# A change to a kernel

A Trainium2 kernel in Tile. Each change is traced through the code before it is run; then its result is given, and at the end why.

## The inputs

From the reference program:

~~~python
kernel_name = 'mk_adj_preln_d4_adj_64_f64ac3'
~~~

The reference program's inputs, by name, type and shape:

~~~text
x: float32 [16, 1024, 64]
adj: float32 [16, 1024, 1024]
nodemask: bool [16, 1024]
L0_gnn_W1: float32 [64, 64]
L0_gnn_b1: float32 [64]
L0_gnn_W2: float32 [64, 64]
L0_gnn_b2: float32 [64]
L0_gnn_W_ih: float32 [192, 64]
L0_gnn_b_ih: float32 [192]
L0_gnn_W_hh: float32 [192, 64]
L0_gnn_b_hh: float32 [192]
L1_gnn_kernel: float32 [64, 64]
L2_gnn_W1: float32 [64, 128]
L2_gnn_b1: float32 [128]
L2_gnn_W2: float32 [128, 64]
L2_gnn_b2: float32 [64]
~~~

## The kernel

This version passes the check below. Parts that the changes do not touch are left out, as marked.

~~~python
from contextlib import ExitStack
import concourse.bass as bass
import concourse.tile as tile
from concourse import mybir
from concourse.bass import ds
from concourse.masks import make_identity
from concourse._compat import with_exitstack
F32 = mybir.dt.float32
F16 = mybir.dt.float16
BF16 = mybir.dt.bfloat16
I32 = mybir.dt.int32
U8 = mybir.dt.uint8
AF = mybir.ActivationFunctionType
ALU = mybir.AluOpType
AX = mybir.AxisListType
P = 128
EPS = 1e-5
STRIP = 1
DEPTH = 5
# ... lines 20 to 27 left out
CODE = 8388608.0
NBITS = 1024.0
HEAVY = (
# ... lines 31 to 35 left out
    (88, 40, 15, 16, 12, 15),
)
# ... lines 38 to 46 stand in the diff
for _ts, _k in LIGHT:
    for _t in _ts:
        OFFS[_t] = sum(k for ts, k in LIGHT for t in ts if t < _t)
NLIGHT = sum(k * len(ts) for ts, k in LIGHT)
SEG_A, SEG_B, SEG_C = 26, 14, 16
CODES = {t: 8 * r for t, r in ROUNDS.items()}
COFF = {t: sum(CODES[q] for q in CODES if q < t) for t in CODES}
NCODES = sum(CODES.values())
NCX = 5 + 2 * P
USED = {1: 13, 2: 10, 3: 9, 4: 7, 5: 6, 6: 5, 7: 4}
NETS = (
# ... lines 58 to 61 left out
def odd_even_layers(n_keys):
    n = 1
    while n < n_keys:
        n *= 2
    layers, p = [], 1
    while p < n:
# ... lines 68 to 108 left out
        out, before = [], [a[:] for a in alive]
# ... lines 110 to 157 left out
class Order:
# ... lines 159 to 174 left out
    def after(self, engine, x):
        return self.ready.get(x, 0.0) + (0.27 if engine == "P" else 0.1 if engine == "T" else 0.035)
# ... lines 177 to 222 left out
class Pool:
    def __init__(self, pool, order, bufs):
        self.pool, self.order, self.bufs = pool, order, bufs
    def tile(self, shape, dtype, name, tag=None, bufs=None):
        kw = {} if bufs is None else {"bufs": bufs}
        if tag is not None:
            kw["tag"] = tag
        x = self.pool.tile(shape, dtype, name=name, **kw)
        slots = self.order.slots.setdefault((id(self), tag or name), [])
        n = bufs or self.bufs
        if len(slots) >= n:
            self.order.follows[x.tensor.name] = slots[-n]
        slots.append(x.tensor.name)
        return x
# ... lines 237 to 250 left out
    def close(self, x):
        self.order.open.remove(x.tensor.name)
# ... lines 253 to 339 left out
):
    nc = tc.nc
    B, N, H = x.shape
    NT = N // P
# ... lines 344 to 346 left out
    const = ctx.enter_context(tc.tile_pool(name="const", bufs=1))
    dram = ctx.enter_context(tc.tile_pool(name="dram", bufs=1, space=bass.MemoryType.DRAM))
    ident = const.tile([P, P], F32, name="ident")
# ... lines 350 to 413 left out
    def bias(i):
# ... lines 415 to 419 left out
    def lists_for_all():
        order = Order()
        V, A, T = Engine(nc.vector, "V", order), Engine(nc.scalar, "A", order), Engine(nc.tensor, "T", order)
        G_, S_ = Engine(nc.gpsimd, "P", order), Engine(nc.sync, "S", order)
        def pool(name, bufs, **kw):
            return Pool(main.enter_context(tc.tile_pool(name=name, bufs=bufs, **kw)), order, bufs)
        lc, st = pool("lc", 1), pool("st", DEPTH)
        ap_, wp, qp = pool("ap", 1), pool("wp", 1), pool("qp", 1)
        ps1 = pool("ps1", 4, space=bass.MemoryType.PSUM)
        ps2 = pool("ps2", 2, space=bass.MemoryType.PSUM)
        def bank(dtype=F32):
            return ps1.take([P, 512 * 4 // mybir.dt.size(dtype)], dtype, "bank")
# ... lines 432 to 506 left out
        back23 = lc.tile([P, 1], F32, name="back23")
# ... lines 508 to 516 left out
        NW = NLIGHT + NTOP
        kid = lc.tile([P, NW], F32, name="kid")
        for ts, k in LIGHT:
            o = OFFS[ts[0]]
            nc.gpsimd.iota(
                kid[:, o : o + k * len(ts)].rearrange("p (a k) -> p a k", k=k), [[0, len(ts)], [1, k]],
                base=0, channel_multiplier=0, allow_small_or_imprecise_dtypes=True,
            )
        nc.gpsimd.iota(kid[:, NLIGHT:NW], [[1, NTOP]], base=0, channel_multiplier=0, allow_small_or_imprecise_dtypes=True)
        wts = lc.tile([P, 3], F32, name="wts")
        for i in range(3):
            nc.vector.memset(wts[:, i : i + 1], QWEIGHTS[i])
        cap = lc.tile([P, NT], F32, name="cap")
        row = lc.tile([P, 1], F32, name="row")
        nc.gpsimd.iota(row, [[1, 1]], base=0, channel_multiplier=1, allow_small_or_imprecise_dtypes=True)
        step = lc.tile([P, 1], F32, name="step")
        nc.vector.memset(cap[:, 0:1], float(HEAVY[0][5]))
        for c, e in zip(HEAVY, HEAVY[1:]):
            nc.vector.tensor_scalar(step, row, float(e[0]), float(e[5] - c[5]), ALU.is_ge, ALU.mult)
            nc.vector.tensor_add(cap[:, 0:1], cap[:, 0:1], step)
        for t in range(1, NT):
            nc.vector.memset(cap[:, t : t + 1], float(USED[t] - 1))
        endm = lc.tile([P, 32], F16, name="endm")
        nc.vector.memset(endm, 0.0)
# ... lines 541 to 553 stand in the diff
                "adjT": dram.tile([N, N], F32, name=f"adjT{i}"),
            }
            D.append(d)
        fill_weights(wp)
        for d in D:
            nc.gpsimd.dma_start(d["tab"][0:1, :], pad[0:1, 0:H])
            if NFLAT > NLIST:
                nc.gpsimd.dma_start(d["idx"][:, NLIST:NFLAT], endm[96:98, 0 : NFLAT - NLIST])
        nets = [in_two_buffers([USED[t] for t in ts], kept, moves) for ts, kept, moves in NETS]
        net16, at16, _ = in_two_buffers((16,), (16,), NET16)
        assert len(set(at16)) == 1
        assert not any(any(at[: kept[0]]) for (_, kept, _), (_, at, _) in zip(NETS, nets))
        def rounds(n, dst, vals, scratch, parts=P):
            for r in range(n):
                V.max(dst[0:parts, 8 * r : 8 * r + 8], vals[0:parts])
                yield ("V",)
                if r < n - 1:
                    V.match_replace(
                        scratch[0:parts], dst[0:parts, 8 * r : 8 * r + 8], vals[0:parts], 0.0
                    )
                    vals = scratch
        def load(b, S):
            d = D[b % DEPTH]
            nm8 = ap_.tile([P, NT], U8, name="nm8", bufs=2)
            S_.dma_start(nm8, nodemask[b])
            S["nm8"] = nm8
            strip = None
            for t in range(NT):
                yield after(f"a{b}.{t}")
# ... lines 583 to 586 left out
                for m in range(0, NT, 4):
                    yield "T", a
                    pt = yield from bank()
# ... lines 590 to 608 left out
        def fetch(b, S):
# ... lines 610 to 613 left out
        def codes(b, S):
            S["cx"] = cx = ap_.tile([P, NT, NCX], F16, name="cx", bufs=2)
# ... lines 616 to 642 left out
        def ranks(b, S):
            yield after(f"code{b}")
            cx, deg = S["cx"], S["deg"]
# ... lines 646 to 649 left out
            V.tensor_copy(cx[:, :, 3], deg)
            V.tensor_copy(cx[:, :, 4], nm)
# ... lines 652 to 656 left out
            pdr = yield from bank(F16)
# ... lines 658 to 661 left out
            ps1.close(pdr)
# ... lines 663 to 666 left out
                    kb[:, t * P : (t + 1) * P], sel[:, t * P : (t + 1) * P], drT, start=True, stop=True
                )
# ... lines 669 to 675 stand in the diff
            ps2.close(kb)
            yield "V", sg
            S["posi"] = posi = st.tile([P, NT], I32, name="posi")
# ... lines 679 to 681 left out
            if b:
                yield after(f"masked{b - 1}")
            S["oh"] = oh = ap_.tile([P, NT, N], F16, name="oh")
# ... lines 685 to 691 stand in the diff
                yield "T", oh, cx
                pb = yield from permuted(oh, cx, (r,), NCX)
                yield "A", pb
                A.activation(info[:, r, :], pb[:, 0:5], AF.Copy, scale=0.125)
                A.copy(k01[:, r, :], pb[:, 5 : 5 + P])
                A.activation(cnt[:, r, :], pb[:, 5 + P : NCX], AF.Copy, scale=0.125)
                ps1.close(pb)
        def permuted(oh, cx, rs, w):
            pb = yield from bank()
            for i, r in enumerate(rs):
                o = pb[:, i * w : (i + 1) * w]
                T.matmul(o, ckl, ckey[:, 0:w], start=True, stop=False)
                for t in range(NT):
                    T.matmul(
# ... lines 706 to 712 stand in the diff
            raw = I32
            yield "V", info
            inf = info[:, 0:2, :]
            half_i = ap_.tile([P, 2], I32, name="half_i", bufs=2)
# ... lines 717 to 746 left out
                    )
                    yield ("V",)
# ... lines 749 to 755 stand in the diff
                    )
            yield ("V",)
# ... lines 758 to 761 left out
            def of8(c):
                return c[:, None, :].to_broadcast([P, 4, 8])
            def of4(v):
                return v[:, :, None].to_broadcast([P, 4, 8])
            y4 = ap_.tile([P, 4, 8], F32, name="y4", bufs=2)
            V.tensor_tensor(y4.bitcast(raw), of4(at4[:, 2]).bitcast(raw), of8(dpow).bitcast(raw), ALU.bitwise_and)
# ... lines 768 to 773 left out
            c4 = ap_.tile([P, 4, 8], F32, name="c4", bufs=2)
            V.tensor_tensor_scan(
                c4.rearrange("p a k -> p (a k)"), first8.rearrange("p a k -> p (a k)"),
# ... lines 777 to 779 left out
            V.tensor_tensor(c4, c4, of4(r4), ALU.is_equal)
            yield ("V",)
            V.tensor_mul(c4, c4, f4)
            yield ("V",)
            V.tensor_mul(y4, y4, c4)
            yield ("V",)
            cut = ap_.tile([P, 4], F32, name="cut", bufs=2)
            V.reduce_max(cut, y4, AX.X)
            yield ("V",)
            V.tensor_mul(c4, c4, of8(neg8))
            yield ("V",)
# ... lines 791 to 798 stand in the diff
                yield ("V",)
            pbs = []
            for i in range(2):
                q = yield from bank()
                pbs.append(q)
                T.matmul(q, ckl, cmask, start=True, stop=False)
# ... lines 805 to 811 stand in the diff
                        T.matmul(
                            pbs[n // 4][:, n % 4 * P : (n % 4 + 1) * P], oc[:, n * P : (n + 1) * P], E[:, t, :],
# ... lines 814 to 838 stand in the diff
                pb = yield from permuted(oh, cx, rs, w)
                yield "A", pb
                v = pb[:, 0 : len(rs) * w].rearrange("p (r c) -> p r c", c=w)
                A.copy(keys[:, rs[0] : rs[-1] + 1, :], v[:, :, 5:w])
                if rs[0]:
                    A.activation(info[:, rs[0] : rs[-1] + 1, :], v[:, :, 0:5], AF.Copy, scale=0.125)
                ps1.close(pb)
                if rs[0] == 0:
                    yield "V", keys, own
                    k2 = keys[:, 0:2, :]
                    V.tensor_tensor(k2.bitcast(raw), k2.bitcast(raw), own.bitcast(raw), ALU.bitwise_and)
                    yield ("V",)
# ... lines 851 to 870 stand in the diff
            yield ("V",)
            fl = ap_.tile([P, 10], F32, name="fl", bufs=2)
# ... lines 873 to 878 stand in the diff
            mh = ap_.tile([P, 256], F32, name="mh", tag="mk", bufs=1)
            yield from rounds(4, KH, ch, mh)
# ... lines 881 to 883 left out
            yield "V", sg2
            V.tensor_tensor(
                sg2.bitcast(raw), sg2.bitcast(raw),
                spow[:, :, None].to_broadcast([P, 2, P]).bitcast(raw), ALU.bitwise_and,
            )
            yield ("V",)
# ... lines 890 to 895 stand in the diff
            LB = ap_.tile([P, SEG_C], F16, name="LB", bufs=2)
            mra = ap_.tile([P, P], F16, name="mra", bufs=2)
            yield from rounds(2, LB, sc[:, 1, :], mra)
            yield "S", LB
            S_.dma_start(d["cl"][0:8, :].rearrange("r (s k) -> (r s) k", s=8), LA[64:128, 0:SEG_C])
            S_.dma_start(d["cl"][8:16, :].rearrange("r (s k) -> (r s) k", s=8), LB[0:64])
            cl = ap_.tile([16, 8 * SEG_C], F16, name="cl", bufs=2)
            yield "S", d["cl"]
            S_.dma_start(cl, d["cl"][:, :])
            cs = ap_.tile([P, 3], F32, name="cs", bufs=2)
            for i, v in enumerate((LA, LB, LH)):
                ja = ap_.tile([P, 32], F16, name="ja", bufs=1)
# ... lines 908 to 918 stand in the diff
                T.matmul(pl[:, 0:1], bsel[:, i, :], c16[:, i : i + 1], start=i == 0, stop=i == 1)
            m0 = ap_.tile([P, 1], F32, name="m0", bufs=2)
# ... lines 921 to 923 left out
            ps1.close(pl)
            cd = ap_.tile([P, 8 * NCODES], F32, name="cd", bufs=1)
            yield from decoded(cd, KL, NCODES)
# ... lines 927 to 929 left out
            yield from rounds(7, LC, cl, mrc, 16)
# ... lines 931 to 933 left out
            V.reduce_max(fl[:, 8:9], fe, AX.X)
# ... lines 935 to 937 left out
            base = 0
            for ci, (r0, nr, k, _, _, _) in enumerate(HEAVY):
                o = d["idx"][:, base : base + nr // 2 * k].rearrange("h (a k) -> a h k", k=k)
# ... lines 941 to 986 left out
            ps1.close(pih)
# ... lines 988 to 991 left out
            mx = ap_.tile([P, NW], F32, name="mx")
            for ts, k in LIGHT:
                o, n = OFFS[ts[0]], len(ts)
                g = mm[:, ts[0] : ts[-1] + 1]
                V.reduce_sum(g, nz[:, o : o + k * n].rearrange("p (a k) -> p a k", k=k), AX.X)
                yield ("V",)
                V.tensor_copy(
                    mx[:, o : o + k * n].rearrange("p (a k) -> p a k", k=k), g[:, :, None].to_broadcast([P, n, k])
# ... lines 1000 to 1003 left out
            V.reduce_max(flags[:, b : b + 1], fl, AX.X)
            yield ("V",)
            V.tensor_copy(mx[:, NLIGHT:NW], m0.to_broadcast([P, NTOP]))
# ... lines 1007 to 1013 stand in the diff
            A.activation(u, u, AF.Abs)
            for i in range(3):
                A.activation(
                    u[:, i, :], u[:, i, :], AF.Relu, bias=wts[:, i : i + 1], scale=-QWEIGHTS[i]
                )
            yield "V", u
            V.tensor_add(u[:, 0, :], u[:, 0, :], u[:, 1, :])
            yield ("V",)
# ... lines 1022 to 1037 stand in the diff
            V.reduce_sum(s, X, AX.X)
            V.tensor_scalar(s, s, -1.0 / H, None, ALU.mult)
            xc = wp.tile([P, NT, H], F32, name="ln_xc", tag="t2" + who, bufs=2)
            V.tensor_add(xc, X, over_h(s))
# ... lines 1042 to 1046 left out
            V.reduce_sum(v, sq, AX.X)
            yield "A", v
            A.activation(v, v, AF.Sqrt, bias=eps, scale=1.0 / H)
            yield "V", v
            V.reciprocal(v, v)
            if h is None:
# ... lines 1053 to 1057 left out
        def transposed(h, dst):
            for i in range(NH):
                yield "T", h
                pt = yield from bank()
# ... lines 1062 to 1066 left out
        def back(srcT):
            yield "T", srcT
            pa = yield from bank()
# ... lines 1070 to 1079 left out
            order.stages.insert(0, [f"stream{b}.{k}", tiles(), "S", (), None])
            return ams
        def propagated(b, h, k, ams, own=False):
# ... lines 1083 to 1085 left out
            for m in range(NT):
# ... lines 1087 to 1089 left out
                for i in range(NH):
                    sl = slice(i * 512, (i + 1) * 512)
                    T.matmul(
                        pm[i][0:nf], h[:, m, :], am[:, sl], start=(m == 0), stop=(m == NT - 1 and not own)
                    )
                wp.close(am)
            if own:
                for m in range(NT):
                    o = pm[m // 4][0:H, m % 4 * P : (m % 4 + 1) * P]
                    T.matmul(o, h[:, m, :], ident, start=False, stop=(m % 4 == 3))
            return big
        def evicted(pm, dst, func=AF.Copy, bias=0.0):
            for i in range(NH):
                q = pm[i] if isinstance(pm, list) else pm[:, i * 512 : (i + 1) * 512]
                yield "A", q
                A.activation(dst[:, i * 512 : (i + 1) * 512], q[0 : dst.shape[0], :], func, bias=bias)
                if isinstance(pm, list):
                    ps1.close(q)
            if not isinstance(pm, list):
                ps2.close(pm)
        def product(w, xT):
            pm = []
            for i in range(NH):
                q = yield from bank()
                T.matmul(q[0 : w.shape[1]], w, xT[:, i * 512 : (i + 1) * 512], start=True, stop=True)
                pm.append(q)
            return pm
        def dense01(b, S):
            X = wp.tile([P, NT, H], F32, name="X", bufs=2)
            S_.dma_start(X, x[b].rearrange("(t p) h -> p t h", p=P))
            h = yield from layernorm_relu(X)
            cat = wp.tile([P, N], F32, name="cat")
            yield from transposed(h, cat[0:H, :])
            yield "T", cat
# ... lines 1124 to 1127 left out
            p2 = yield from bank()
            T.matmul(p2, *bias(0), start=True, stop=False)
# ... lines 1130 to 1135 left out
            ps1.close(p2)
            pm = yield from propagated(b, m2x, 0, ams)
            yield "A", pm
            A.copy(m1T[H : H + 1, :], pm[H : H + 1, :])
            yield from evicted(pm, cat[H:P], AF.Relu)
            yield "T", m1T
            pr = yield from bank()
# ... lines 1143 to 1195 left out
            pa = yield from back(g1[0:H])
# ... lines 1197 to 1211 left out
        def gather_heavy(b, S):
# ... lines 1213 to 1215 left out
            S["hb"] = hb = [qp.tile([P, NSLOT], F32, name="hb0", bufs=2), None]
            base = 0
# ... lines 1218 to 1228 left out
            for c in range(NCOL + late):
# ... lines 1230 to 1238 left out
                if c % 4 == 0:
                    pt = yield from bank()
# ... lines 1241 to 1268 left out
        if True:
# ... lines 1270 to 1274 left out
            def merges(bufs, cur, width, p, unit, low=0):
                src, dst = bufs[cur], bufs[1 - cur]
# ... lines 1277 to 1314 left out
                while k >= 1:
                    src, dst = bufs[cur], bufs[1 - cur]
# ... lines 1317 to 1325 left out
        def network(plan, view, each=2):
            k = 0
            for step in plan:
                if step is None:
                    yield ("V",)
                    continue
                op, bi, bj, ob, i, dist, stp, nr, ln, c = step
                o = i if op == "min" else i + dist
                V.tensor_tensor(
                    view(ob, o, stp, nr, ln, c), view(bi, i, stp, nr, ln, c), view(bj, i + dist, stp, nr, ln, c),
# ... lines 1336 to 1338 left out
                if k % each == 0:
                    yield ("V",)
# ... lines 1341 to 1349 stand in the diff
                v = hb[bf]
                ap = [list(q) for q in v.ap]
                return bass.AP(
                    tensor=v.tensor, offset=v.offset + first,
                    ap=[ap[0], [16, NSLOT // 16], [stp, nr], [1, ln]],
# ... lines 1355 to 1357 left out
            ends = {16: cur}
            while p < 256:
                ns = [(n, c[3] == 2 * p and 2 * c[4] <= c[3]) for n, c in zip(sizes, HEAVY) if c[3] >= 2 * p]
                low = sum(n for n, half in ns if half)
# ... lines 1362 to 1386 stand in the diff
            ts, fills = NETS[g][0], nets[g][2]
            for q in range(len(ts)):
                for k, _, _, ln in strided_runs(sorted(k for f, k, t in fills if f == bf and t == q)):
                    A.copy(
                        x.rearrange("p (k w) -> p k w", w=len(ts) * H)[:, k : k + ln, q * H : (q + 1) * H],
                        pad[:, 0:H][:, None, :].to_broadcast([P, ln, H]),
                    )
        def gather_light(b, S, g):
            ts = NETS[g][0]
            n, width = USED[ts[0]], len(ts) * H
            S["s", g] = s = qp.tile([P, n * width], F32, name=f"s{g}", bufs=LIGHTBUFS[g])
            far(s, g, 0)
            yield "P", D[b % DEPTH]["tab"], S["idxL"]
            keys = s.rearrange("p (k w) -> p k w", w=width)
            for q, t in enumerate(ts):
                at = slice(q * H, (q + 1) * H)
                for j in range(USED[t]):
                    gather(b, keys[:, j, at], S["idxL"][:, OFFS[t] + j : OFFS[t] + j + 1])
                    yield ("P",)
        def sort_light(b, S, g):
            ts, kept, _ = NETS[g]
            n, width = USED[ts[0]], len(ts) * H
            plan = nets[g][0]
            bufs = [S["s", g], qp.tile([P, n * width], F32, name=f"o{g}", tag="other")]
            far(bufs[1], g, 1)
            def view(bf, first, stp, nr, ln, c):
                v = bufs[bf]
                ap = [list(q) for q in v.ap]
                inner = [[1, ln * width]] if c == len(ts) else [[width, ln], [1, c * H]]
                return bass.AP(
                    tensor=v.tensor, offset=v.offset + first * width, ap=[ap[0], [stp * width, nr]] + inner
                )
            yield from network(plan, view)
        def sum_light(b, S, g):
            d = D[b % DEPTH]
            ts, kept, _ = NETS[g]
            width = len(ts) * H
            keys = S["s", g].rearrange("p (k w) -> p k w", w=width)
            for k in range(kept[0]):
                yield "A", S["s", g], S["wl"]
                for q, t in enumerate(ts):
# ... lines 1428 to 1452 stand in the diff
            nm, rs = S["nm"], S["rs"]
            X = wp.tile([P, NT, H], F32, name="Xr")
            S_.dma_start(X, d["x1"].rearrange("(t p) h -> p t h", p=P))
            h2 = wp.tile([P, NT, H], F32, name="h2r")
            S_.dma_start(h2, d["tab"][1 : N + 1, :].rearrange("(t p) h -> p t h", p=P))
# ... lines 1458 to 1488 left out
            pa = yield from back(g3[0:H])
# ... lines 1490 to 1497 left out
            V.tensor_add(res, X, u3)
            yield "S", res
            S_.dma_start(out[b].rearrange("(t p) h -> p t h", p=P), res)
        def after(*names):
            return lambda: all(n in order.done for n in names)
        def loads(b, S):
            if b:
                yield after(f"load{b - 1}")
            if b >= DEPTH:
                yield after(f"rear{b - DEPTH}")
            yield from load(b, S)
        def fetching(b, S):
            if b:
                yield after(f"fetch{b - 1}")
            yield from fetch(b, S)
        def coding(b, S):
            if b:
                yield after(f"code{b - 1}")
            if b >= 2:
                yield after(f"masked{b - 2}")
# ... lines 1518 to 1527 stand in the diff
        def middle(b, S):
            if b:
                yield after(f"mid{b - 1}")
            yield after(f"load{b}")
            yield from dense01(b, S)
        def gathers(b, S):
            yield after(f"list{b}", f"mid{b}")
# ... lines 1535 to 1541 stand in the diff
                if b >= LIGHTBUFS[g]:
                    yield after(f"sum{b - LIGHTBUFS[g]}.{g}")
                yield from gather_light(b, S, g)
                yield f"gl{b}.{g}"
        def sorts(b, S):
            if b:
                yield after(f"sort{b - 1}")
            yield after(f"gh{b}")
# ... lines 1550 to 1558 stand in the diff
                yield from sum_light(b, S, g)
                yield f"sum{b}.{g}"
# ... lines 1561 to 1576 stand in the diff
        pf = ps1.tile([P, 512], F32, "bank", tag="bank0", bufs=1)
        nc.vector.tensor_scalar(flags, flags, 0.0, None, ALU.is_gt)
# ... lines 1579 to 1581 left out
        nc.vector.reduce_sum(tot, pf[0:1, 0:B], AX.X)
# ... lines 1583 to 1585 left out
    flag_d = dram.tile([B, 1], I32, name="flag_d")
    nc.sync.dma_start(flag_d.rearrange("b o -> o b"), flag_i[:, 0:B])
    state = ctx.enter_context(tc.tile_pool(name="state", bufs=1))
    ones_n = state.tile([P, N], BF16, name="ones_n")
    nc.vector.memset(ones_n, 1.0)
    ps1 = ctx.enter_context(tc.tile_pool(name="ps1", bufs=2, space=bass.MemoryType.PSUM))
    ps2 = ctx.enter_context(tc.tile_pool(name="ps2", bufs=3, space=bass.MemoryType.PSUM))
    def bank(dtype=F32):
        return ps1.tile([P, 512 * 4 // mybir.dt.size(dtype)], dtype, name="bank", tag="bank")
# ... lines 1595 to 1598 left out
    def one_graph(b):
        X = state.tile([P, NT, H], F32, name="X")
# ... lines 1601 to 1609 left out
        with tc.tile_pool(name="mask", bufs=1) as mp:
            nb = mp.tile([P, NT, N], BF16, name="nb")
            rank = mp.tile([P, NT, N], F16, name="rank")
            for t in range(NT):
# ... lines 1614 to 1617 left out
                pt = bank2()
# ... lines 1619 to 1638 left out
            cut = mp.tile([P, 2, NT], F32, name="cut")
# ... lines 1640 to 1674 left out
        with tc.tile_pool(name="work", bufs=1) as wp:
# ... lines 1676 to 1690 left out
            def transposed(h, dst):
                pt = bank2()
# ... lines 1693 to 1695 left out
            def aggregate(src):
                pa = bank()
# ... lines 1698 to 1766 left out
            pa = aggregate(tr)
# ... lines 1768 to 1777 left out
            while k <= N:
                j = k // 2
                while j >= 1:
                    src, dst = srt
                    if k == N and j == 1:
                        dst = last[:, 1 : N + 1]
# ... lines 1784 to 1805 left out
            with tc.tile_pool(name="chan", bufs=2) as cp:
# ... lines 1807 to 1855 left out
            pa = aggregate(h)
# ... lines 1857 to 1873 left out
_OUT = ((16, 1024, 64), "float32")
# ... lines 1875 to 1879 left out
):
# ... lines 1881 to 1905 left out
    for name, v in ins.items():
        v = _np.ascontiguousarray(v)
        arrays[f"in_{name}_dram"] = v
        args.append(nc.dram_tensor(f"in_{name}_dram", v.shape, mybir.dt.from_np(v.dtype), kind="ExternalInput").ap())
    args.append(nc.dram_tensor("out_dram", _OUT[0], mybir.dt.from_np(_np.dtype(_OUT[1])), kind="ExternalOutput").ap())
# ... lines 1911 to 1914 left out
~~~

## The check

Each version is built for the chip and then run in the instruction-level simulator with its race detector on. The run must end, and the outputs must be finite and agree with the reference within bounds. A version can fail by a data race, a semaphore race, a deadlock, NaN or inf, wrong values, a read of memory that it has not written, or a refusal by the build. The simulator fills memory that was never written with NaN and refuses most reads of bytes that still belong to an earlier tile. Tile gives a tile its slot at its first write; tiles of one tag take their slots in the order in which the code first writes them, while other ready work may be reordered; a deadlock over slots is found when the kernel is built.

## Change 1, to the kernel above

~~~diff
--- before.py
+++ after.py
@@ -38,9 +38,14 @@
 NLIST = sum(c[1] // 2 * c[2] for c in HEAVY)
 NFLAT = -(-NLIST // P) * P
 NSLOT = sum(c[1] // 2 * c[3] for c in HEAVY)
-NKEEP = sum(c[1] // 2 * c[4] for c in HEAVY)
 NCOL = NFLAT // P
 NTOP = max(c[4] for c in HEAVY)
+PLACES = [s // 2 if 2 * q <= s else s for _, _, _, s, q, _ in HEAVY]
+CHUNKS = []
+for _c, (_q, (_, _nr, _, _, _, _)) in enumerate(zip(PLACES, HEAVY)):
+    _n, _f = _nr // 2, P // _q
+    CHUNKS += [(_c, _a, min(_f, _n - _a)) for _a in range(0, _n, _f)]
+NCHUNK = len(CHUNKS)
 LIGHT = (((1,), 16), ((2, 3), 10), ((4, 5, 6, 7), 8))
 ROUNDS = {1: 2, 2: 2, 3: 1, 4: 1, 5: 1, 6: 1, 7: 1}
 OFFS = {}
@@ -541,13 +546,26 @@
         nc.vector.memset(endm[0:32, SEG_A : SEG_A + 1], 1.0)
         nc.vector.memset(endm[32:64, SEG_B : SEG_B + 1], 1.0)
         nc.vector.memset(endm[64:128, SEG_C - 1 : SEG_C], 1.0)
+        marks = {}
+        for q in sorted(set(PLACES)):
+            marks[q] = mark = lc.tile([P, 2 * H], F32, name=f"mark{q}")
+            nc.vector.memset(mark, 1.0)
+            for sign, off in ((1, 0), (-1, q - 1)):
+                nc.gpsimd.affine_select(
+                    out=mark, in_=mark, pattern=[[-sign * q, 2 * H]], compare_op=ALU.is_ge, fill=0.0,
+                    base=sign * q * H + off, channel_multiplier=sign,
+                )
+        def mark(k):
+            c, a, _ = CHUNKS[k]
+            pair = HEAVY[c][0] // 2 + a
+            return marks[PLACES[c]][:, H - pair : 2 * H - pair]
         D = []
         for i in range(DEPTH):
             d = {
                 "seg": dram.tile([32, P], F32, name=f"seg{i}"),
                 "cl": dram.tile([16, 8 * SEG_C], F16, name=f"cl{i}"),
                 "idx": dram.tile([2, NFLAT], F16, name=f"idx{i}"),
-                "wd": dram.tile([2, NKEEP], BF16, name=f"wd{i}"),
+                "wd": dram.tile([2, NCHUNK, P], F32, name=f"wd{i}"),
                 "tab": dram.tile([N + 1, H], F32, name=f"tab{i}"),
                 "agg": dram.tile([N, H], F32, name=f"agg{i}"),
                 "x1": dram.tile([N, H], F32, name=f"x1{i}"),
@@ -669,7 +687,7 @@
             sg = ap_.tile([P, NT], F32, name="sg", bufs=2)
             for t in range(NT):
                 yield "A", kb
-                junk = ap_.tile([P, N], BF16, name="junk", tag="oc", bufs=2)
+                junk = ap_.tile([P, N], BF16, name="junk", tag="oc", bufs=1)
                 A.activation(
                     junk, kb, AF.Sign, bias=nkey[:, t : t + 1], accum_out=sg[:, t : t + 1]
                 )
@@ -685,7 +703,7 @@
             for t in range(NT):
                 yield ("V",)
                 V.tensor_scalar(oh[:, t, :], iota1, pos1[:, t : t + 1], 8.0, ALU.is_equal, ALU.mult)
-            S["info"] = info = ap_.tile([P, NT, 5], F32, name="info", bufs=2)
+            S["info"] = info = ap_.tile([P, NT, 5], F32, name="info", bufs=3)
             S["cnt"] = cnt = ap_.tile([P, 2, P], F16, name="cnt", bufs=2)
             S["k01"] = k01 = ap_.tile([P, 2, P], F32, name="k01", bufs=1)
             for r in range(2):
@@ -706,7 +724,7 @@
                         o, oh[:, t, r * P : (r + 1) * P], cx[:, t, 0:w], start=False, stop=t == NT - 1
                     )
             return pb
-        def lists(b, S):
+        def cuts(b, S):
             d = D[b % DEPTH]
             yield after(f"rank{b}")
             info, k01, cnt, oh, cx = S["info"], S["k01"], S["cnt"], S["oh"], S["cx"]
@@ -749,7 +767,7 @@
             yield "V", k01
             for t in range(2):
                 for i in range(2):
-                    jk = ap_.tile([P, P], F32, name="jk", tag="mk")
+                    jk = ap_.tile([P, P], F32, name="jk")
                     V.scalar_tensor_tensor(
                         jk, iota_o, at[:, 0, t, i : i + 1], k01[:, t, :], ALU.is_equal, ALU.mult,
                         accum_out=at[:, 2, t, i : i + 1],
@@ -791,8 +809,6 @@
             bit = ap_.tile([P, 4], F32, name="bit", bufs=2)
             V.reduce_sum(bit, c4, AX.X)
             yield ("V",)
-            codes = ap_.tile([P, NT, P], F32, name="codes", tag="keys")
-            A.activation(codes, cx[:, :, 5 : 5 + P], AF.Copy, bias=CODE)
             E = ap_.tile([P, 2, P], F16, name="E", bufs=2)
             for t in range(2):
                 V.tensor_scalar(E[:, t, :], iota_o, info[:, t, 1:2], info[:, t, 2:3], ALU.is_equal, ALU.mult)
@@ -805,7 +821,7 @@
             for t in range(2):
                 for i in range(2):
                     yield ("V",)
-                    oc = ap_.tile([P, N], F16, name="oc", bufs=2)
+                    oc = ap_.tile([P, N], F16, name="oc", bufs=1)
                     V.tensor_scalar(oc, iota1, cut[:, 2 * t + i : 2 * t + i + 1], None, ALU.is_equal)
                     yield "T", oc, E
                     for n in range(NT):
@@ -814,25 +830,27 @@
                             start=False, stop=t == i == 1 and n % 4 == 3,
                         )
             for i in range(2):
+                c4 = cx[:, 4 * i : 4 * i + 4, 5 : 5 + P]
+                codes = ap_.tile([P, 4, P], F32, name="codes")
+                A.activation(codes, c4, AF.Copy, bias=CODE)
                 yield "V", pbs[i], codes
-                ci = codes[:, 4 * i : 4 * i + 4, :].rearrange("p n o -> p (n o)")
+                ci = codes.rearrange("p n o -> p (n o)")
                 V.tensor_tensor(ci.bitcast(raw), ci.bitcast(raw), pbs[i].bitcast(raw), ALU.bitwise_and)
-                yield ("V",)
                 ps1.close(pbs[i])
                 yield "A", codes
-                A.activation(
-                    cx[:, 4 * i : 4 * i + 4, 5 : 5 + P], codes[:, 4 * i : 4 * i + 4, :], AF.Identity, bias=back23
-                )
-            own = ap_.tile([P, 2, P], F32, name="own", tag="cd")
+                A.activation(c4, codes, AF.Identity, bias=back23)
+            own = ap_.tile([P, 2, P], F32, name="own")
             for t in range(2):
-                o0 = ap_.tile([P, P], F32, name="o0", tag="mk")
+                o0 = ap_.tile([P, P], F32, name="o0", tag="jk")
                 V.tensor_scalar(own[:, t], iota_o, at[:, 0, t, 0:1], bit[:, 2 * t : 2 * t + 1], ALU.is_equal, ALU.mult)
                 yield ("V",)
                 V.tensor_scalar(o0, iota_o, at[:, 0, t, 1:2], bit[:, 2 * t + 1 : 2 * t + 2], ALU.is_equal, ALU.mult)
                 yield ("V",)
                 V.scalar_tensor_tensor(own[:, t], own[:, t], CODE + 256.0 * NBITS - 1.0, o0, ALU.add, ALU.add)
                 yield ("V",)
-            keys = ap_.tile([P, NT, P], F32, name="keys")
+            if b:
+                yield after(f"keyed{b - 1}")
+            S["keys"] = keys = ap_.tile([P, NT, P], F32, name="keys")
             w = 5 + P
             for rs in ((0, 1), (2, 3, 4), (5, 6, 7)):
                 yield "T", oh, cx
@@ -851,20 +869,23 @@
                     V.scalar_tensor_tensor(keys[:, 0, :], E[:, 0, :], -8.0, keys[:, 0, :], ALU.mult, ALU.add)
                     yield "S", keys
                     S_.dma_start(d["seg"][:, :], keys[0:32, 0, :])
-                    sg2 = ap_.tile([P, 2, P], F32, name="sg2", bufs=1)
+                    S["sg2"] = sg2 = ap_.tile([P, 2, P], F32, name="sg2", bufs=1)
                     yield "S", d["seg"]
                     for g in range(2):
                         S_.dma_start(
                             sg2[:, g, :], d["seg"][16 * g : 16 * g + 16, None, :].to_broadcast([16, 8, P])
                         )
             yield f"masked{b}"
+        def lists(b, S):
+            d = D[b % DEPTH]
+            info, keys, sg2, raw = S["info"], S["keys"], S["sg2"], I32
             def decoded(dst, codes, n):
-                y = ap_.tile([P, n, 8], F32, name="y", tag="y")
+                y = dst.rearrange("p (n k) -> p n k", k=8)
                 k = codes[:, :, None].to_broadcast([P, n, 8])
                 p8, c8 = (c[:, None, :].to_broadcast([P, n, 8]) for c in (dpow, dcol))
                 V.tensor_tensor(y.bitcast(raw), k.bitcast(raw), p8.bitcast(raw), ALU.bitwise_and)
                 yield ("V",)
-                V.tensor_sub(dst.rearrange("p (n k) -> p n k", k=8), y, c8)
+                V.tensor_sub(y, y, c8)
                 yield ("V",)
             LF = ap_.tile([P, NLIGHT + 1], F32, name="LF", bufs=1)
             V.memset(LF, 0.0)
@@ -873,6 +894,11 @@
             KH = ap_.tile([P, 32], F32, name="KH", bufs=1)
             mk = ap_.tile([P, P], F32, name="mk", bufs=1)
             yield from rounds(4, KH, keys[:, 0, :], mk)
+            KL = ap_.tile([P, NCODES], F32, name="KL", bufs=1)
+            for t in range(1, NT):
+                yield ("V",)
+                mk = ap_.tile([P, P], F32, name="mk", bufs=1)
+                yield from rounds(ROUNDS[t], KL[:, COFF[t] : COFF[t] + CODES[t]], keys[:, t, :], mk)
             ch = ap_.tile([P, 256], F32, name="ch", tag="cd", bufs=1)
             yield from decoded(ch, KH, 32)
             KH = ap_.tile([P, 32], F32, name="KH", bufs=1)
@@ -890,6 +916,7 @@
             sc = ap_.tile([P, 2, P], F16, name="sc", bufs=1)
             V.tensor_scalar(sc, sg2, scol[:, 0:1], 0.0, ALU.subtract, ALU.max)
             yield ("V",)
+            yield f"keyed{b}"
             LA = ap_.tile([P, 32], F16, name="LA", bufs=2)
             mra = ap_.tile([P, P], F16, name="mra", bufs=2)
             yield from rounds(4, LA, sc[:, 0, :], mra)
@@ -908,11 +935,6 @@
                 A.activation(ja[:, 0 : v.shape[1]], v, AF.Sign, accum_out=cs[:, i : i + 1])
             c16 = ap_.tile([P, 2], F16, name="c16", bufs=2)
             A.copy(c16, cs[:, 0:2])
-            KL = ap_.tile([P, NCODES], F32, name="KL", bufs=1)
-            for t in range(1, NT):
-                yield ("V",)
-                mk = ap_.tile([P, P], F32, name="mk", bufs=1)
-                yield from rounds(ROUNDS[t], KL[:, COFF[t] : COFF[t] + CODES[t]], keys[:, t, :], mk)
             yield "T", c16
             pl = yield from bank()
             for i in range(2):
@@ -1007,7 +1029,7 @@
             yield ("V",)
             V.tensor_scalar(mx, mx, -1.0, None, ALU.add)
             yield ("V",)
-            u = ap_.tile([P, 3, NW], F32, name="u", tag="y")
+            u = ap_.tile([P, 3, NW], F32, name="u", tag="cd")
             for i in range(3):
                 V.scalar_tensor_tensor(u[:, i, :], mx, -TAUS[i], kid, ALU.mult, ALU.add)
             yield "A", u
@@ -1022,16 +1044,20 @@
             S["wl"] = wl = st.tile([P, NLIGHT], F32, name="wl")
             V.tensor_add(wl, u[:, 0, 0:NLIGHT], u[:, 2, 0:NLIGHT])
             yield ("V",)
-            w = ap_.tile([P, NTOP], BF16, name="w", bufs=2)
+            w = ap_.tile([P, NTOP], F32, name="w", bufs=1)
             V.tensor_add(w, u[:, 0, NLIGHT:NW], u[:, 2, NLIGHT:NW])
             yield "S", w
-            base = 0
-            for r0, nr, _, _, q, _ in HEAVY:
-                S_.dma_start(
-                    d["wd"][:, base : base + nr // 2 * q].rearrange("h (a k) -> a h k", k=q),
-                    w[r0 : r0 + nr, 0:q],
-                )
-                base += nr // 2 * q
+            k = 0
+            while k < NCHUNK:
+                c, a, f = CHUNKS[k]
+                n = sum(e[0] == c and e[2] == f for e in CHUNKS[k:])
+                r0, q = HEAVY[c][0] + 2 * a, PLACES[c]
+                for e in range(k, k + n):
+                    S_.dma_start(
+                        d["wd"][:, e, 0 : f * q].rearrange("h (a k) -> a h k", k=q),
+                        w[r0 + 2 * f * (e - k) : r0 + 2 * f * (e - k + 1), 0:q],
+                    )
+                k += n
         def layernorm_relu(X, h=None, who="m"):
             yield "V", X
             s = wp.tile([P, NT], F32, name="ln_s", bufs=2)
@@ -1341,9 +1367,8 @@
         def sort_heavy(b, S):
             d = D[b % DEPTH]
             hb = S["hb"]
-            wb = qp.tile([P, NKEEP], BF16, name="wb", bufs=1)
-            for i in range(2):
-                S_.dma_start(wb[i * H : (i + 1) * H, :], d["wd"][i : i + 1, :].to_broadcast([H, NKEEP]))
+            S["wr"] = wr = qp.tile([2 * NCHUNK, P], F32, name="wr")
+            S_.dma_start(wr, d["wd"].rearrange("h c p -> (h c) p"))
             hb[1] = qp.tile([P, NSLOT], F32, name="hb1", tag="other")
             sizes = [c[1] // 2 * c[3] for c in HEAVY]
             def view(bf, first, stp, nr, ln, _):
@@ -1362,25 +1387,60 @@
                 cur = yield from merges(hb, cur, sum(n for n, _ in ns) - low, p, 1, low)
                 p *= 2
                 ends[p] = cur
-            agh = qp.tile([P, 64], F32, name="agh", bufs=2)
-            base = pair = kept = 0
-            for (_, nr, _, s, q, _), n in zip(HEAVY, sizes):
-                st_ = s // 2 if 2 * q <= s else s
-                v = hb[ends[s]][:, base : base + nr // 2 * st_].rearrange("p (a s) -> p a s", s=st_)[:, :, 0:q]
-                wv = wb[:, kept : kept + nr // 2 * q].rearrange("p (a s) -> p a s", s=q)
-                V.tensor_mul(v, v, wv)
-                V.reduce_sum(agh[:, pair : pair + nr // 2], v, AX.X)
-                yield ("V",)
-                base += n
-                kept += nr // 2 * q
-                pair += nr // 2
-            yield "T", agh
+            yield f"sorted{b}"
+            S["ends"] = hb[0], hb[1], ends
+        def sum_heavy(b, S):
+            d = D[b % DEPTH]
+            yield after(f"heavy{b}")
+            h0, h1, ends = S["ends"]
+            wr = S["wr"]
+            yield "T", wr
             pa = yield from bank()
-            T.transpose(pa[0:64, 0:P], agh, ident)
+            T.transpose(pa[:, 0 : 2 * NCHUNK], wr, ident[0 : 2 * NCHUNK, 0 : 2 * NCHUNK])
             yield "A", pa
+            wt = qp.tile([P, 2 * NCHUNK], F32, name="wt", bufs=1)
+            A.copy(wt, pa[:, 0 : 2 * NCHUNK])
+            ps1.close(pa)
+            bases, base = [], 0
+            for _, nr, _, s, q, _ in HEAVY:
+                bases.append(base)
+                base += nr // 2 * s
+            po = None
+            for k0 in range(0, NCHUNK, 4):
+                ks = range(k0, min(k0 + 4, NCHUNK))
+                yield "T", h0, h1
+                pt = yield from bank()
+                for k in ks:
+                    c, a, f = CHUNKS[k]
+                    q = PLACES[c]
+                    v = (h0, h1)[ends[HEAVY[c][3]]][:, bases[c] + a * q : bases[c] + (a + f) * q]
+                    T.transpose(pt[0 : f * q, (k - k0) * P : (k - k0 + 1) * P], v, ident)
+                    if k == NCHUNK - 1:
+                        yield f"summed{b}"
+                yield "A", pt, wt
+                hw = qp.tile([P, 4, P], F32, name="hw", bufs=1)
+                for k in ks:
+                    n = CHUNKS[k][2] * PLACES[CHUNKS[k][0]]
+                    for i in range(2):
+                        o = slice(i * H, (i + 1) * H)
+                        A.activation(
+                            hw[0:n, k - k0, o], pt[0:n, (k - k0) * P + i * H : (k - k0) * P + (i + 1) * H],
+                            AF.Copy, scale=wt[0:n, i * NCHUNK + k : i * NCHUNK + k + 1],
+                        )
+                    yield ("A",)
+                ps1.close(pt)
+                yield "T", hw
+                if po is None:
+                    po = yield from bank()
+                for k in ks:
+                    n = CHUNKS[k][2] * PLACES[CHUNKS[k][0]]
+                    T.matmul(
+                        po[0:H, 0:P], mark(k)[0:n, :], hw[0:n, k - k0, :], start=k == 0, stop=k == NCHUNK - 1
+                    )
+            yield "A", po
             aghT = qp.tile([64, P], F32, name="aghT", bufs=1)
-            A.copy(aghT, pa[0:64, 0:P])
-            ps1.close(pa)
+            A.copy(aghT, po[0:64, 0:P])
+            ps1.close(po)
             yield "S", aghT
             S_.dma_start(d["agg"][0:P, :].rearrange("(a h) c -> a (h c)", h=2), aghT)
         def far(x, g, bf):
@@ -1428,25 +1488,31 @@
                     if k < kept[q]:
                         v = keys[:, k, q * H : (q + 1) * H]
                         A.activation(v, v, AF.Copy, scale=S["wl"][:, OFFS[t] + k : OFFS[t] + k + 1])
-            yield "V", S["s", g]
-            count = [sum(k < c for c in kept) for k in range(kept[0])]
-            m = kept[0]
-            while m > 1:
-                h = (m + 1) // 2
-                k = h
-                while k < m:
-                    e = k
-                    while e < m and count[e] == count[k]:
-                        e += 1
-                    o = keys[:, k - h : e - h, 0 : count[k] * H]
-                    V.tensor_add(o, o, keys[:, k:e, 0 : count[k] * H])
-                    k = e
-                m = h
-                yield ("V",)
-            yield "S", S["s", g]
+            po = yield from bank()
+            for q in range(len(ts)):
+                for k in range(kept[q]):
+                    if k % 4 == 0:
+                        yield "T", S["s", g]
+                    T.matmul(
+                        po[0:H, q * P : (q + 1) * P], keys[:, k, q * H : (q + 1) * H], ident,
+                        start=k == 0, stop=k == kept[q] - 1,
+                    )
+            yield "A", po
+            sT = S["s", g][0:H, 0 : len(ts) * P]
+            A.copy(sT, po[0:H, 0 : len(ts) * P])
+            ps1.close(po)
+            yield "T", sT
+            po = yield from bank()
+            for q in range(len(ts)):
+                T.transpose(po[:, q * H : (q + 1) * H], sT[:, q * P : (q + 1) * P], ident[0:H, 0:H])
+            yield "A", po
+            sN = S["s", g][:, len(ts) * P : len(ts) * P + width]
+            A.copy(sN, po[:, 0:width])
+            ps1.close(po)
+            yield "S", sN
             S_.dma_start(
                 d["agg"][ts[0] * P : (ts[-1] + 1) * P, :].rearrange("(t p) h -> p t h", p=P),
-                keys[:, 0, :].rearrange("p (t h) -> p t h", h=H),
+                sN.rearrange("p (t h) -> p t h", h=H),
             )
         def dense23(b, S):
             d = D[b % DEPTH]
@@ -1518,10 +1584,17 @@
             yield after(f"s{b}.0")
             yield from codes(b, S)
         def ranking(b, S):
+            if b >= 3:
+                yield after(f"list{b - 3}")
             if b:
                 yield after(f"rank{b - 1}")
             yield from ranks(b, S)
+        def cutting(b, S):
+            if b:
+                yield after(f"cut{b - 1}")
+            yield from cuts(b, S)
         def listing(b, S):
+            yield after(f"masked{b}")
             if b:
                 yield after(f"list{b - 1}")
             yield from lists(b, S)
@@ -1535,7 +1608,7 @@
             if b:
                 yield after(f"gath{b - 1}")
             if b >= 2:
-                yield after(f"heavy{b - 2}")
+                yield after(f"summed{b - 2}")
             yield from gather_heavy(b, S)
             yield f"gh{b}"
             for g in range(len(NETS)):
@@ -1550,9 +1623,13 @@
             yield from sort_heavy(b, S)
             yield f"heavy{b}"
             for g in range(len(NETS)):
-                yield after(f"gl{b}.{g}")
+                yield after(f"gl{b}.{g}", f"summed{b}")
                 yield from sort_light(b, S, g)
                 yield f"light{b}.{g}"
+        def sumh(b, S):
+            if b:
+                yield after(f"sumh{b - 1}")
+            yield from sum_heavy(b, S)
         def sums(b, S):
             for g in range(len(NETS)):
                 yield after(f"light{b}.{g}")
@@ -1561,16 +1638,16 @@
         def rear(b, S):
             if b:
                 yield after(f"rear{b - 1}")
-            yield after(f"heavy{b}", f"sums{b}")
+            yield after(f"sumh{b}", f"sums{b}")
             yield from dense23(b, S)
         for b in range(B):
             S = {}
             for name, stage in (
-                ("rear", rear), ("mid", middle), ("fetch", fetching), ("load", loads), ("code", coding), ("rank", ranking), ("list", listing),
-                ("gath", gathers), ("sort", sorts), ("sums", sums),
+                ("rear", rear), ("mid", middle), ("fetch", fetching), ("load", loads), ("code", coding), ("rank", ranking), ("cut", cutting), ("list", listing),
+                ("gath", gathers), ("sort", sorts), ("sumh", sumh), ("sums", sums),
             ):
                 order.add(f"{name}{b}", stage(b, S))
-        first = {"rear": 0, "sums": 0, "gath": 0, "conv": 1, "mid": 1, "list": 1, "rank": 1, "code": 1, "load": 2, "fetch": 2, "sort": 7}
+        first = {"rear": 0, "sums": 0, "sumh": 0, "gath": 0, "conv": 1, "mid": 1, "list": 1, "cut": 1, "rank": 1, "code": 1, "load": 2, "fetch": 2, "sort": 7}
         order.stages.sort(key=lambda q: first[q[0].rstrip("0123456789")])
         with tc.manual_schedule():
             order.run()
~~~

### Trace

1. Hunks in order. NKEEP goes; PLACES, CHUNKS and NCHUNK come. `marks` tiles and `mark(k)` come, and `wd` becomes `[2, NCHUNK, P]` F32. Tag `oc` drops to one buffer; `info` rises to three. `lists` splits into `cuts` and `lists`. `jk`, `codes`, `own` and `o0` change tags. `keys` and `sg2` go through S under `keyed`. `decoded` works in place. KL moves up, and `u` moves to tag `cd`. `w` becomes F32, stored chunk by chunk. `sort_heavy` loads `wr`; `sum_heavy` is new, on PE and ACT. `sum_light` sums on PE. Stages `cut` and `sumh` and the marker `summed` appear.

2. PLACES and CHUNKS, last class `(88, 40, 15, 16, 12, 15)`. The slot count is 16 and the kept count 12; 2*12 <= 16 is false, so the place is 16. `_n` = 20 pairs and `_f` = 128 // 16 = 8. The range 0, 8, 16 gives chunks of 8, 8 and min(8, 4) = 4 pairs. The final chunk therefore covers 4 * 16 = 64 lanes, not 128. The other classes are left out.

3. Does `mark` place ones rightly? The first select keeps p - q*j + q*H >= 0; the second keeps -p + q*j - q*H + q - 1 >= 0. Together j - H = p // q. Slicing from H - pair makes column pair + p // q, which is the wanted pair. For the last chunk, pair = 44 + 16 = 60, and four places give columns 60 to 63. The slice 4:68 lies inside 2*H = 128. The index arithmetic holds.

4. `oc` at one buffer: `yield "T", oc, E` follows each write, and the next tile of the tag takes the slot once its accesses are released. This only serialises. `junk` is not read; its ACT writes go one by one.

5. `info` lives from ranks to lists and now has three slots. Rank b waits for `list{b - 3}`, so the reuse waits for the last reader. Closed by `yield after(f"list{b - 3}")`.

6. `keys` and `sg2` have one slot each. Cut b writes them only after `yield after(f"keyed{b - 1}")`. `keyed` stands after the KH rounds, the moved KL rounds and `V.tensor_scalar(sc, sg2, ...)`. Every reader printed stands before it, and `listing` waits for `masked{b}`, so the S entries exist. KL stays live until `decoded(cd, KL, NCODES)` and nothing printed reuses its tag between.

7. `codes` per half: `c4` is copied by ACT, ANDed on VectorE with a PSUM input and an SBUF input, then written back to `c4` by ACT. One PSUM tensor input is allowed; the Trainium skill's PSUM page forbids only two. Both bank closes follow the read. The name `c4` hides the earlier tile, whose last printed reader, `V.reduce_sum(bit, c4, AX.X)`, is above.

8. `decoded` writes `y`, a view of `dst`, then subtracts in place. Same elements, same order, and a yield between; Tile tracks the dependency. `u` in tag `cd` is written after the unseen readers of `cd`; those lines are left out, but nothing printed shows an older tile read late.

9. Who writes `wd`? `d["wd"][:, e, 0 : f * q]` from `w[...]`. Last class: k at chunk a = 0, f = 8, n counts two entries; rows 88 to 103 and 104 to 119 fill 128 columns each. Then a = 16, f = 4, rows 120 to 127, columns 0:64. Columns 64:128 of that chunk, for both halves h, are not written.

10. Who reads `wd`? `S_.dma_start(wr, d["wd"].rearrange("h c p -> (h c) p"))` takes all NCHUNK * 128 columns. So rows NCHUNK - 1 and 2 * NCHUNK - 1 of `wr` receive 64 columns that nobody wrote. Could another line fill them? The set-up loop `for d in D:` writes only `tab` and the tail of `idx`, the latter as an explicit pad. No hunk adds a fill, and an old left-out line could not suit the new shape and dtype. The earlier `wd` was `[2, NKEEP]`, covered exactly by the sum of nr // 2 * q. The gap is new, and graph 0 already meets it.

11. Is the gap harmless because it is unused? ACT scales take `wt[0:n, ...]` with n = 64, so the final chunk's bad lanes are not used there. But the DMA reads them, and `T.transpose(pa[:, 0 : 2 * NCHUNK], wr, ident...)` takes them in. The Trainium skill's TensorE page describes a transpose as a matmul against identity in transpose mode; if products are formed, NaN in lane 64 of one row reaches lane 64 of every column. Either way `A.copy(wt, pa[:, 0 : 2 * NCHUNK])` copies all 128 lanes. So the unwritten data is read by a DMA, PE and ACT.

12. Slot life of the heavy buffers: `summed` is yielded after the last transpose of h0 and h1. Gather b waits for `summed{b - 2}` with two hb0 slots; light sorts wait for `summed{b}` before reusing tag `other`. `wr` of b+1 follows `sort{b}`, which contains the light sorts, hence follows the transpose of `wr`.

13. `sum_heavy` PSUM: `po` is held across chunks with `start=k == 0`; `pt` is another bank, so no other group clears its bits. The bank allocator and its waiting rule are left out, so a hold-and-wait over four banks cannot be settled here.

14. `sum_light`: each q opens with `start=k == 0` in one bank. The PSUM page says this clears bits, not data, and group q is complete before q + 1 begins, so earlier sums stand. `sT` plus `sN` need 576 of 2496 and 768 of 1792 columns. ACT overwrites keys only after `yield "A", po` on the finished sums.

15. Extra places beyond the kept count: weights come from Relu(w - w*|kid - tau*mx|), zero past the last used rank. Whether `w[..., 0:q]` fits NTOP for every class rests on left-out HEAVY rows; 16 would exceed it only if all kept counts were below 16.

16. Weighing: the uncovered half of the last `wd` chunk is certain on every schedule and is met at the first `wr` load, before any NaN could reach an output. The bank wait is only possible. The forecast is a read of never-written DRAM, with NaN in `wt` as the other face of the same fault.

Verdict before the run: it reads memory that it has not written, or goes out of bounds (chance of passing: 10 in 100).

### Result

The version produced NaN or inf.

~~~text
NonfiniteError: wd0_282 has 128 nan elements, 3.125%
~~~

## Trying a fix

Steps 9 and 10 found it: `wd0_282` is graph 0's `wd`. Its 128 NaN are two halves times 64 columns; 3.125% makes 4096 elements, so NCHUNK is 16 and only one chunk is short. A set-up fill keeps the whole-tile load defined.

~~~diff
--- before.py
+++ after.py
@@ -578,4 +578,8 @@
             if NFLAT > NLIST:
                 nc.gpsimd.dma_start(d["idx"][:, NLIST:NFLAT], endm[96:98, 0 : NFLAT - NLIST])
+            for e, (c, _, f) in enumerate(CHUNKS):
+                n = f * PLACES[c]
+                if n < P:
+                    nc.gpsimd.dma_start(d["wd"][:, e, n:P], marks[PLACES[c]][0:2, 0 : P - n])
         nets = [in_two_buffers([USED[t] for t in ts], kept, moves) for ts, kept, moves in NETS]
         net16, at16, _ = in_two_buffers((16,), (16,), NET16)
~~~

Each `wd` gets its 64 missing columns in both halves once. The source, columns 0:64 of a mark tile, is zero by the selects, and later stores never touch those bytes, so every graph's load is defined. No SBUF is added; five small DMAs join the set-up. The remaining risk is a second fault behind the first: places beyond the kept count now pass through the transposes, and the new sums have not been compared yet. The build itself already passed. Chance of passing: 77 in 100.

The patched version passed the check.

It was not run on a chip. The run confirms that the 64 columns left over in both halves were the fault and that no second one which the check can see was hidden behind it. The patch cures it: the loop over `CHUNKS` fills every short chunk once per `wd` buffer, before any load. It gives up no overlap and no part of the change.

## Why change 1 failed

The rule that decides is the check's own: memory never written holds NaN, and a load reads all that its access pattern names, used later or not. Before the change, loads and stores of `wd` both covered exactly NKEEP columns.

On a chip, stale finite values there would go unused. What a stale NaN would do in the transpose against identity is not shown by any run here.

The trace in hindsight. Steps 9 and 10 decided it, and both hold. The cause was reached; step 16 put the never-written read first and NaN in `wt` as its other face, while the message reports the NaN in the `wd` buffer itself. Step 10 partly rested on a guess that no left-out line fills the gap; the message settles it. Step 13's bank doubt and step 15's width doubt rest on left-out lines; the patched version keeps the lines they question and passed, so the check clears both. Step 8 also left unseen readers of `cd`, whose tag use the patched version keeps. How transpose mode treats a NaN, raised in step 11, stays open (not run).

To carry over. When a DRAM staging tile is padded to whole chunks of P columns, compare the columns the stores cover in every partial chunk with those the load takes, even if later compute slices the padding away.
